# Three-layer compressed interaction network over embeddings with a dense top network

A Trainium2 kernel in raw Bass, and a series of changes to it. Each change is traced through the code, then its result is given.

The kernel gathers 39 embedding rows per example, forms two layers of field interactions and a third as a sum, and feeds the pooled features with dense inputs through a three-matmul top network. It works in 8 blocks of 128 rows; a block has 4 chunks and 16 tiles, and its program is 160 slots, ten PSUM banks of products per tile. PE fills a ring of five banks, ACT scales the even banks into `prod`, DVE accumulates the odd banks into `dve_sum`, GPSIMD folds `prod`, and DVE joins both into `x2`, which PE contracts into `ps_y`. Each of these four engines walks the same slots in its own program order and prepares the layer-0 units of later chunks in between, while SP moves the copies, shifts and diagonals by DMA. Counting semaphores alone order the engines, so each wait names a running total of increments.

## The inputs

The reference program's inputs, by name, type and shape:

~~~text
dense_ctx: float32 [1024, 16]
ids: int32 [1024, 39]
tbl_0: float32 [125000, 16]
tbl_1: float32 [1250, 16]
tbl_2: float32 [1000, 16]
tbl_3: float32 [1250, 16]
tbl_4: float32 [125000, 16]
tbl_5: float32 [12500, 16]
tbl_6: float32 [1250, 16]
tbl_7: float32 [125000, 16]
tbl_8: float32 [1000, 16]
tbl_9: float32 [1250, 16]
tbl_10: float32 [12500, 16]
tbl_11: float32 [1000, 16]
tbl_12: float32 [125000, 16]
tbl_13: float32 [125000, 16]
tbl_14: float32 [1250, 16]
tbl_15: float32 [12500, 16]
tbl_16: float32 [1000, 16]
tbl_17: float32 [125000, 16]
tbl_18: float32 [1250, 16]
tbl_19: float32 [1000, 16]
tbl_20: float32 [12500, 16]
tbl_21: float32 [125000, 16]
tbl_22: float32 [1250, 16]
tbl_23: float32 [1000, 16]
tbl_24: float32 [125000, 16]
tbl_25: float32 [12500, 16]
tbl_26: float32 [1250, 16]
tbl_27: float32 [1250, 16]
tbl_28: float32 [12500, 16]
tbl_29: float32 [12500, 16]
tbl_30: float32 [12500, 16]
tbl_31: float32 [1250, 16]
tbl_32: float32 [1000, 16]
tbl_33: float32 [125000, 16]
tbl_34: float32 [125000, 16]
tbl_35: float32 [125000, 16]
tbl_36: float32 [1250, 16]
tbl_37: float32 [12500, 16]
tbl_38: float32 [125000, 16]
W_top1: float32 [400, 512]
b_top1: float32 [512]
W_top2: float32 [512, 256]
b_top2: float32 [256]
W_top3: float32 [256, 1]
L0_rec_W0: float32 [128, 1521]
L0_rec_b0: float32 [128]
L0_rec_W1: float32 [128, 4992]
L0_rec_b1: float32 [128]
L0_rec_W2: float32 [128, 4992]
L0_rec_b2: float32 [128]
~~~

## The kernel

This version passes the check below.

~~~python
from contextlib import ExitStack
import concourse.bass as bass
from concourse import mybir
F32 = mybir.dt.float32
F32R = mybir.dt.float32r
I32 = mybir.dt.int32
ALU = mybir.AluOpType
ACT = mybir.ActivationFunctionType
AX = mybir.AxisListType
P = 128
B, F, D, H = 1024, 39, 16, 128
N_CIN = 3
DENSE = 16
TOP1, TOP2 = 512, 256
BLOCK_ROWS = 128
BLOCKS = B // BLOCK_ROWS
BLOCK_COLS = BLOCK_ROWS * D
CHUNKS = 4
CHUNK = BLOCK_COLS // CHUNKS
TILES = BLOCK_COLS // P
TPC = TILES // CHUNKS
TILE_ROWS = P // D
COPIES = 3
PAIRS = COPIES * F
UNITS = -(-(F // 2 + 1) // COPIES)
JB = 4
BANKS = -(-F // JB)
T_RING = 5
Z_RING = 4
A_RING = 4
JOIN_AT = (1, 2, 3, 4)
JOINS = len(JOIN_AT)
J1 = F + 1
JPAD = 40
ACT_BANKS = (0, 2, 4, 6, 8)
FIELDS_OF = [min(JB, F - JB * q) for q in range(BANKS)]
DVE_BANKS = tuple(q for q in range(BANKS) if q not in ACT_BANKS)
DVE_UNITS = sum(FIELDS_OF[q] for q in DVE_BANKS)
DVE_ADDS = 4
GP_ADDS = {1: 3, 2: 5, 3: 7}
GP_STEPS = len(GP_ADDS) + 1
DVE_LOW = tuple(range(1, UNITS, 2))
DIAG_RING = 2 * TPC
ETR = 4
Y_AT = [42, 46, 50, 54] + [BANKS * (s + 2) + 1 for s in range(4, TILES)]
L2_FROM, L2_SLOTS, L2_EACH = 17, 20, 2
SLOTS = TILES * BANKS
CHUNK_SLOTS = TPC * BANKS
STEP = 4
Z_AT, Z_HI_AT, Z_LO_AT, SUM_AT = -4, -1, 0, 9
X0_TURN_AT, X0_T_AT, X1_HI_AT, X1_LO_AT = 3, 5, 34, 35
TURN_AT = [2 * CHUNK_SLOTS + x for x in (20, 23, 26, 29)]
GATHER_FROM, GATHER_STEP = 3 * CHUNK_SLOTS + 1, 3
GATHERS_FIRST = -(-(SLOTS - GATHER_FROM) // GATHER_STEP)
def dve_units_before(q):
    return sum(FIELDS_OF[x] for x in DVE_BANKS if x < q)
def low_part_count(chunk, t):
    return (UNITS // 2 if t in DVE_LOW else UNITS - UNITS // 2) * chunk + t // 2 + 1
def act_banks_before(q):
    return sum(1 for x in ACT_BANKS if x < q)
def cin_tower(nc, ids, dense_t, w0_fwd, w0_rev, w1, w2, b0, b1_rows, b2, ident, mask,
              w_top1, w_top1_dense, b_top1, w_top2, b_top2, w_top3, out, tables):
    with ExitStack() as ctx:
        def sb(name, shape, dt=F32):
            return ctx.enter_context(nc.sbuf_tensor(name, shape, dt))
        def bank(name):
            return ctx.enter_context(nc.psum_tensor(name, [P, 512], F32))
        def sem(name):
            return ctx.enter_context(nc.semaphore(name))
        w1_hi = sb("w1_hi", [P, F * H], F32R)
        w1_lo = sb("w1_lo", [P, F * H], F32R)
        w2_sb = sb("w2_sb", [P, F, H])
        w0_hi = sb("w0_hi", [PAIRS, UNITS, H], F32R)
        w0_lo = sb("w0_lo", [PAIRS, UNITS, H], F32R)
        ident_sb = sb("ident_sb", [P, P])
        b0_sb = sb("b0_sb", [P, 1])
        b1_sb = sb("b1_sb", [P, H])
        b2_sb = sb("b2_sb", [P, 1])
        b0_d = sb("b0_d", [P, 1])
        b2_d = sb("b2_d", [P, 1])
        wt1_dense = sb("wt1_dense", [DENSE, TOP1])
        wt3 = sb("wt3", [P, TOP2 // P])
        bt1 = sb("bt1", [P, TOP1 // P])
        bt2 = sb("bt2", [P, TOP2 // P])
        ids_cur = sb("ids_cur", [P, F], I32)
        emb = sb("emb", [P, F * D])
        x0 = sb("x0", [2 * F, BLOCK_COLS])
        x0_copies = sb("x0_copies", [PAIRS, 2, CHUNK])
        x0_shifted = sb("x0_shifted", [PAIRS, A_RING, CHUNK])
        x0_t = sb("x0_t", [P, TILES, JPAD])
        z = sb("z", [PAIRS, Z_RING, CHUNK])
        z_hi = sb("z_hi", [PAIRS, Z_RING, CHUNK], F32R)
        z_lo = sb("z_lo", [PAIRS, Z_RING, CHUNK], F32R)
        x1_hi = sb("x1_hi", [P, BLOCK_COLS], F32R)
        x1_lo = sb("x1_lo", [P, BLOCK_COLS], F32R)
        prod = sb("prod", [P, 2, len(ACT_BANKS), JB * H])
        gp_sum = sb("gp_sum", [P, 2, 2, H])
        dve_sum = sb("dve_sum", [P, 2, 2, H])
        x2 = sb("x2", [P, 4, H])
        x0_diag = sb("x0_diag", [P, DIAG_RING, TILE_ROWS, JPAD])
        y_sb = sb("y_sb", [P, JPAD, BLOCK_ROWS])
        feat = sb("feat", [P, N_CIN, B])
        dense = x0_shifted[0:DENSE, 0:B // CHUNK, :].rearrange("p a n -> p (a n)")
        even = prod[:, 0].rearrange("p a n -> p (a n)")
        wt1 = even[:, 0:N_CIN * TOP1].rearrange("p (n m) -> p n m", n=N_CIN)
        wt2 = even[:, N_CIN * TOP1:N_CIN * TOP1 + TOP1 // P * TOP2].rearrange("p (n m) -> p n m", n=TOP1 // P)
        w2_flat = w2_sb[:, :, :].rearrange("p j h -> p (j h)")
        h1 = w2_flat[:, 0:4 * 512].rearrange("p (m n) -> p m n", m=TOP1 // P)
        h2 = w2_flat[:, 4 * 512:6 * 512].rearrange("p (m n) -> p m n", m=TOP2 // P)
        y_out = w2_flat[0:1, 6 * 512:6 * 512 + B]
        w1_raw = y_sb[:, 0:F, :].rearrange("p j h -> p (j h)")
        raw = prod[:, :, :, :].rearrange("p a b c -> p (a b c)")
        n_w0 = UNITS * H
        w0_fwd_raw = raw[0:PAIRS, 0:n_w0]
        w0_rev_raw = raw[0:PAIRS, n_w0:2 * n_w0]
        ps_t = [bank(f"ps_t{i}") for i in range(T_RING)]
        ps_turn = bank("ps_turn")
        ps_x1 = bank("ps_x1")
        ps_y = bank("ps_y")
        consts_in = sem("consts_in")
        mask_in = sem("mask_in")
        w0_in = sem("w0_in")
        w1_in = sem("w1_in")
        w2_in = sem("w2_in")
        top_in = sem("top_in")
        ids_in = sem("ids_in")
        emb_in = sem("emb_in")
        out_done = sem("out_done")
        w0_folded = sem("w0_folded")
        w0_split = sem("w0_split")
        w1_hi_set = sem("w1_hi_set")
        w1_split = sem("w1_split")
        bias_scaled = sem("bias_scaled")
        emb_turned = sem("emb_turned")
        x0_set = sem("x0_set")
        x0_twice = sem("x0_twice")
        copies_in = [sem(f"copies_in{i}") for i in range(2)]
        shifted_in = [sem(f"shifted_in{i}") for i in range(A_RING)]
        x0_turned = sem("x0_turned")
        x0_t_set = sem("x0_t_set")
        z_set = sem("z_set")
        z_hi_set = sem("z_hi_set")
        z_lo_gp = sem("z_lo_gp")
        z_lo_dve = sem("z_lo_dve")
        z_used = sem("z_used")
        x1_hi_set = sem("x1_hi_set")
        x1_done = sem("x1_done")
        bank_done = sem("bank_done")
        dve_steps = sem("dve_steps")
        act_scaled = sem("act_scaled")
        gp_steps = sem("gp_steps")
        joined = sem("joined")
        diag_in = [sem(f"diag_in{i}") for i in range(2)]
        y_done = sem("y_done")
        y_set = sem("y_set")
        l2_done = sem("l2_done")
        l1_feat_set = sem("l1_feat_set")
        l2_feat_set = sem("l2_feat_set")
        feat0_done = sem("feat0_done")
        top_mm = sem("top_mm")
        top_act = sem("top_act")
        block = ctx.enter_context(nc.Block())
        def z_lo_set(t):
            return z_lo_dve if t in DVE_LOW else z_lo_gp
        def ring_before(chunk, t):
            return (chunk, t - Z_RING) if t >= Z_RING else (chunk - 1, t - Z_RING + UNITS)
        def position(s, q):
            return s * BANKS + q
        def layer0_at(p):
            c, u = p // CHUNK_SLOTS + 1, p % CHUNK_SLOTS
            return [(c // CHUNKS, c % CHUNKS, u), ((c + 1) // CHUNKS, (c + 1) % CHUNKS, u - CHUNK_SLOTS)]
        def layer0_first():
            return [x for u in range(-CHUNK_SLOTS, CHUNK_SLOTS) for x in ((0, u), (1, u - CHUNK_SLOTS))]
        @block.sync
        def _(sp):
            sp.dma_start(ids_cur[:, :], ids[0]).then_inc(ids_in, 16)
            sp.dma_start(ident_sb[:, :], ident).then_inc(consts_in, 16)
            for i in range(DIAG_RING):
                sp.dma_start(x0_diag[:, i], mask).then_inc(mask_in, 16)
            sp.dma_start(b0_sb[:, :], b0).then_inc(consts_in, 16)
            sp.dma_start(b1_sb[:, :], b1_rows).then_inc(consts_in, 16)
            sp.dma_start(b2_sb[:, :], b2).then_inc(consts_in, 16)
            sp.dma_start(w0_fwd_raw, w0_fwd).then_inc(w0_in, 16)
            sp.dma_start(w0_rev_raw, w0_rev).then_inc(w0_in, 16)
            sp.dma_start(w1_raw, w1).then_inc(w1_in, 16)
            sp.dma_start(w2_sb[:, :, :], w2).then_inc(w2_in, 16)
            for t, d in ((wt1_dense[:, :], w_top1_dense), (bt1[:, :], b_top1), (bt2[:, :], b_top2),
                         (wt3[:, :], w_top3)):
                sp.dma_start(t, d).then_inc(top_in, 16)
            def next_ids(k):
                sp.wait_ge(emb_in, 16 * F * k)
                src = ids[k] if isinstance(k, int) else ids[bass.ds(k, 1)].rearrange("a p f -> (a p) f")
                sp.dma_start(ids_cur[:, :], src).then_inc(ids_in, 16)
            def diagonal(k, c):
                chunk = CHUNKS * k + c
                sp.wait_ge(x0_t_set, chunk + 1)
                sp.nop(nofuse=True)
                if not (isinstance(chunk, int) and chunk < 2):
                    sp.wait_ge(y_done, TPC * (chunk - 1))
                for r in range(TILE_ROWS):
                    rows = slice(D * r, D * r + D)
                    sp.dma_start(x0_diag[rows, TPC * (c % 2):TPC * (c % 2 + 1), r, 0:F],
                                 x0_t[rows, TPC * c:TPC * (c + 1), 0:F]).then_inc(diag_in[c % 2], 16)
            def shift(k, c, t):
                n = UNITS * (CHUNKS * k + c) + t
                place = (UNITS * c + t) % A_RING
                if not (isinstance(n, int) and n < A_RING):
                    sp.wait_ge(z_set, n - A_RING + 1)
                for g in range(COPIES):
                    by = min(COPIES * t + g, F // 2)
                    sp.dma_start(x0_shifted[F * g:F * (g + 1), place, :],
                                 x0[by:by + F, CHUNK * c:CHUNK * (c + 1)]).then_inc(shifted_in[place], 16)
            def chunk_inputs(k, c):
                chunk = CHUNKS * k + c
                if c == 0:
                    sp.wait_ge(x0_set, ETR * (k + 1))
                    sp.dma_start(x0[F:2 * F, :], x0[0:F, :]).then_inc(x0_twice, 16)
                if not (isinstance(chunk, int) and chunk < 2):
                    sp.wait_ge(x0_turned, chunk - 1)
                    sp.nop(nofuse=True)
                    sp.wait_ge(z_set, UNITS * (chunk - 1))
                for g in range(COPIES):
                    sp.dma_start(x0_copies[F * g:F * (g + 1), c % 2, :],
                                 x0[0:F, CHUNK * c:CHUNK * (c + 1)]).then_inc(copies_in[c % 2], 16)
                if c == 0:
                    sp.wait_ge(x0_twice, 16 * (k + 1))
                    sp.nop(nofuse=True)
                for t in range(UNITS):
                    shift(k, c, t)
                diagonal(k, c)
            next_ids(1)
            sp.wait_ge(mask_in, 16 * DIAG_RING)
            for c in range(CHUNKS):
                chunk_inputs(0, c)
            next_ids(2)
            chunk_inputs(1, 0)
            with sp.Fori(1, BLOCKS - 2) as k:
                for c in range(1, CHUNKS):
                    chunk_inputs(k, c)
                next_ids(k + 2)
                chunk_inputs(k + 1, 0)
            for c in range(1, CHUNKS):
                chunk_inputs(BLOCKS - 2, c)
            for c in range(CHUNKS):
                chunk_inputs(BLOCKS - 1, c)
            sp.wait_ge(z_set, UNITS * CHUNKS * BLOCKS)
            sp.dma_start(dense, dense_t).then_inc(top_in, 16)
            sp.wait_ge(joined, JOINS * (TILES * BLOCKS - 1))
            sp.dma_start(wt1, w_top1).then_inc(top_in, 16)
            sp.dma_start(wt2, w_top2).then_inc(top_in, 16)
            sp.wait_ge(top_act, 2 * 7)
            sp.dma_start(out.rearrange("b a -> a b"), y_out[:, :]).then_inc(out_done, 16)
            sp.wait_ge(out_done, 16)
        @block.gpsimd
        def _(gp):
            def gather(f):
                gp.indirect_dma_start(emb[:, D * f:D * f + D], None, tables[f],
                                      bass.IndirectOffsetOnAxis(ap=ids_cur[:, f:f + 1], axis=0)).then_inc(emb_in, 16)
            def layer0(k, c, u):
                t, r = divmod(u - Z_LO_AT, STEP)
                if r == 0 and 0 <= t < UNITS and t not in DVE_LOW:
                    n = (k * CHUNKS + c) * UNITS + t
                    b = (c * UNITS + t) % Z_RING
                    gp.wait_ge(z_hi_set, n + 1)
                    if not (isinstance(n, int) and n < Z_RING):
                        gp.wait_ge(z_used, n - Z_RING + 1)
                    gp.tensor_tensor(z_lo[:, b, :], z[:, b, :], z_hi[:, b, :].bitcast(F32),
                                     ALU.subtract).then_inc(z_lo_gp, 1)
            def add(k, s, n, early):
                g = TILES * k + s
                pair = prod[:, s % 2]
                x = list(GP_ADDS).index(n)
                if x > 0:
                    gp.wait_ge(gp_steps, GP_STEPS * g + x)
                gp.wait_ge(act_scaled, len(ACT_BANKS) * g + n + 1)
                gp.tensor_tensor(pair[:, 0, :], pair[:, 0, :], pair[:, n, :], ALU.add).then_inc(gp_steps, 1)
                if x == len(GP_ADDS) - 1:
                    gp.wait_ge(gp_steps, GP_STEPS * g + x + 1)
                    if not (early and s < 2):
                        gp.wait_ge(joined, JOINS * (g - 1))
                    gp.tensor_tensor(gp_sum[:, s % 2].rearrange("p a h -> p (a h)"), pair[:, 0, 0:2 * H],
                                     pair[:, 0, 2 * H:4 * H], ALU.add).then_inc(gp_steps, 1)
            def block_of(k, first, prepares, gathers):
                for p in range(SLOTS):
                    s, q = divmod(p, BANKS)
                    for n, at in GP_ADDS.items():
                        if q == at % BANKS and not (first and p < at):
                            add(k, s - at // BANKS, n, first)
                    for ahead, c, u in layer0_at(p):
                        if ahead == 0 or prepares:
                            layer0(k + ahead, c, u)
                    f, r = divmod(p - GATHER_FROM, GATHER_STEP)
                    if gathers and r == 0 and f >= 0:
                        if f == 0:
                            gp.wait_ge(emb_turned, ETR * (k + 2))
                            gp.wait_ge(ids_in, 16 * (k + 3))
                            gp.nop(nofuse=True)
                        gather(f)
                    f, r = divmod(p, GATHER_STEP)
                    if prepares and r == 0 and f + GATHERS_FIRST < F:
                        if f == 0:
                            gp.nop(nofuse=True)
                        gather(f + GATHERS_FIRST)
            gp.wait_ge(ids_in, 16)
            for f in range(F):
                gather(f)
            for c, u in layer0_first():
                layer0(0, c, u)
            gp.wait_ge(emb_turned, ETR)
            gp.wait_ge(ids_in, 16 * 2)
            for f in range(GATHERS_FIRST):
                gather(f)
            block_of(0, True, True, True)
            with gp.Fori(1, BLOCKS - 2) as k:
                block_of(k, False, True, True)
            block_of(BLOCKS - 2, False, True, False)
            block_of(BLOCKS - 1, False, False, False)
            for n, at in GP_ADDS.items():
                if at >= BANKS:
                    add(BLOCKS - 1, TILES - 1, n, False)
        @block.scalar
        def _(act):
            def turned(k, r):
                if r == 0 and not (isinstance(k, int) and k == 0):
                    act.wait_ge(copies_in[1], 16 * COPIES * (CHUNKS // 2) * k)
                    for place in range(A_RING):
                        act.wait_ge(shifted_in[place], 16 * COPIES * (UNITS * CHUNKS // A_RING) * k)
                act.wait_ge(emb_turned, ETR * k + r + 1)
                act.activation(
                    x0[0:F, :].rearrange("p (b d) -> p d b", d=D)[:, 4 * r:4 * r + 4, :],
                    ps_turn[0:F, :].rearrange("p (d b) -> p d b", d=4), ACT.Copy).then_inc(x0_set, 1)
            def layer0(k, c, u):
                chunk = CHUNKS * k + c
                cols = slice(c * CHUNK, (c + 1) * CHUNK)
                known = isinstance(chunk, int)
                if u == X0_T_AT:
                    act.wait_ge(x0_turned, chunk + 1)
                    if not (known and chunk < CHUNKS):
                        act.wait_ge(dve_steps, DVE_UNITS * TPC * (chunk - CHUNKS + 1))
                        act.wait_ge(diag_in[c % 2], 16 * TILE_ROWS * (2 * k + c // 2 - 1))
                    act.activation(
                        x0_t[:, TPC * c:TPC * (c + 1), 0:F],
                        ps_turn[:, :].rearrange("p (t j) -> p t j", t=TPC)[:, :, 0:F],
                        ACT.Copy).then_inc(x0_t_set, 1)
                t, r = divmod(u - Z_HI_AT, STEP)
                if r == 0 and 0 <= t < UNITS:
                    n = UNITS * chunk + t
                    b = (c * UNITS + t) % Z_RING
                    act.wait_ge(z_set, n + 1)
                    if not (known and n < Z_RING):
                        act.wait_ge(z_used, n - Z_RING + 1)
                        was, tw = ring_before(chunk, t)
                        act.wait_ge(z_lo_set(tw), low_part_count(was, tw))
                    act.activation(z_hi[:, b, :], z[:, b, :], ACT.Copy).then_inc(z_hi_set, 1)
                if u == X1_HI_AT:
                    act.wait_ge(z_used, UNITS * (chunk + 1))
                    if not (known and chunk < CHUNKS):
                        act.wait_ge(bank_done, BANKS * TPC * (chunk - CHUNKS + 1))
                    act.activation(x1_hi[:, cols], ps_x1[:, :], ACT.Identity,
                                   bias=b0_sb[:, 0:1]).then_inc(x1_hi_set, 1)
            def store_y(k, s):
                act.wait_ge(y_done, TILES * k + s + 1)
                act.activation(y_sb[:, :, TILE_ROWS * s:TILE_ROWS * (s + 1)],
                               ps_y[:, 0:TILE_ROWS * JPAD].rearrange("p (b j) -> p j b", j=JPAD),
                               ACT.Copy).then_inc(y_set, 1)
            def cin_features(k):
                act.wait_ge(l2_done, k + 1)
                act.activation(feat[:, 1, bass.ds(BLOCK_ROWS * k, BLOCK_ROWS)], y_sb[:, F, :],
                               ACT.Copy).then_inc(l1_feat_set, 1)
                act.activation(feat[:, 2, bass.ds(BLOCK_ROWS * k, BLOCK_ROWS)], ps_y[:, 0:BLOCK_ROWS],
                               ACT.Identity, bias=b2_d[:, 0:1]).then_inc(l2_feat_set, 1)
            def block_of(k, first, prepares):
                for p in range(SLOTS):
                    s, q = divmod(p, BANKS)
                    g = TILES * k + s
                    if q in ACT_BANKS:
                        n = ACT_BANKS.index(q)
                        if n == 0 and (s >= 2 or not first):
                            act.wait_ge(gp_steps, GP_STEPS * (g - 1))
                        if n == DVE_ADDS and (s >= 2 or not first):
                            act.wait_ge(joined, JOINS * (g - 2) + 2)
                        act.wait_ge(bank_done, BANKS * g + q + 1)
                        for x in range(JB):
                            j = JB * q + x
                            ins = act.activation(prod[:, s % 2, n, H * x:H * (x + 1)],
                                                 ps_t[(BANKS * s + q) % T_RING][:, H * x:H * (x + 1)],
                                                 ACT.Copy, scale=x0_t[:, s, j:j + 1])
                        ins.then_inc(act_scaled, 1)
                    if p - 1 + SLOTS in Y_AT and not first:
                        store_y(k - 1, Y_AT.index(p - 1 + SLOTS))
                    if p == L2_FROM + L2_SLOTS and not first:
                        cin_features(k - 1)
                    if p - 1 in Y_AT:
                        if p - 1 == Y_AT[0] and not first:
                            act.wait_ge(l1_feat_set, k)
                        store_y(k, Y_AT.index(p - 1))
                    for ahead, c, u in layer0_at(p):
                        if ahead == 0 or prepares:
                            layer0(k + ahead, c, u)
                    if prepares and p - 2 in TURN_AT:
                        turned(k + 1, TURN_AT.index(p - 2))
            act.wait_ge(w0_in, 16 * 2)
            act.wait_ge(w0_folded, 1)
            act.activation(w0_hi[:, :, :].rearrange("p t h -> p (t h)"), w0_fwd_raw, ACT.Copy).then_inc(w0_split, 1)
            act.wait_ge(consts_in, 16 * 4)
            act.activation(b0_d[:, :], b0_sb[:, :], ACT.Copy, scale=float(D)).then_inc(bias_scaled, 1)
            act.activation(b2_d[:, :], b2_sb[:, :], ACT.Copy, scale=float(D)).then_inc(bias_scaled, 1)
            act.wait_ge(w1_in, 16)
            act.activation(w1_hi[:, :], w1_raw, ACT.Copy).then_inc(w1_hi_set, 1)
            act.wait_ge(bias_scaled, 2)
            for r in range(ETR):
                turned(0, r)
            for c, u in layer0_first():
                layer0(0, c, u)
            act.wait_ge(w1_split, 1)
            act.wait_ge(w0_split, 2)
            block_of(0, True, True)
            with act.Fori(1, BLOCKS - 1) as k:
                block_of(k, False, True)
            block_of(BLOCKS - 1, False, False)
            for s in range(TILES):
                if Y_AT[s] >= SLOTS:
                    store_y(BLOCKS - 1, s)
            cin_features(BLOCKS - 1)
            for half in range(2):
                for m in range(TOP1 // P):
                    act.wait_ge(top_mm, 7 * half + m + 1)
                    if m == 0 and half == 1:
                        act.wait_ge(top_mm, 6)
                    act.activation(h1[:, m, :], ps_t[m][:, :], ACT.Relu, bias=bt1[:, m:m + 1]).then_inc(top_act, 1)
                for m in range(TOP2 // P):
                    act.wait_ge(top_mm, 7 * half + 5 + m)
                    act.activation(h2[:, m, :], (ps_turn, ps_x1)[m][:, :], ACT.Relu,
                                   bias=bt2[:, m:m + 1]).then_inc(top_act, 1)
                act.wait_ge(top_mm, 7 * half + 7)
                act.activation(y_out[:, 512 * half:512 * half + 512], ps_y[0:1, :], ACT.Copy).then_inc(top_act, 1)
        @block.vector
        def _(dve):
            def layer0(k, c, u):
                chunk = CHUNKS * k + c
                cols = slice(c * CHUNK, (c + 1) * CHUNK)
                known = isinstance(chunk, int)
                t, r = divmod(u - Z_AT, STEP)
                if r == 0 and 0 <= t < UNITS:
                    n = UNITS * chunk + t
                    b = (c * UNITS + t) % Z_RING
                    if t == 0:
                        dve.wait_ge(copies_in[c % 2], 16 * COPIES * (2 * k + c // 2 + 1))
                    if not (known and n < Z_RING):
                        was, tw = ring_before(chunk, t)
                        dve.wait_ge(z_lo_set(tw), low_part_count(was, tw))
                    place = (UNITS * c + t) % A_RING
                    fills = UNITS * CHUNKS // A_RING * k + (UNITS * c + t) // A_RING + 1
                    dve.wait_ge(shifted_in[place], 16 * COPIES * fills)
                    dve.tensor_tensor(z[:, b, :], x0_shifted[:, place, :], x0_copies[:, c % 2, :],
                                      ALU.mult).then_inc(z_set, 1)
                t, r = divmod(u - Z_LO_AT, STEP)
                if r == 0 and t in DVE_LOW:
                    n = UNITS * chunk + t
                    b = (c * UNITS + t) % Z_RING
                    dve.wait_ge(z_hi_set, n + 1)
                    if not (known and n < Z_RING):
                        dve.wait_ge(z_used, n - Z_RING + 1)
                    dve.tensor_tensor(z_lo[:, b, :], z[:, b, :], z_hi[:, b, :].bitcast(F32),
                                      ALU.subtract).then_inc(z_lo_dve, 1)
                if u == X1_LO_AT:
                    dve.wait_ge(x1_hi_set, chunk + 1)
                    dve.scalar_tensor_tensor(x1_lo[:, cols], ps_x1[:, :], b0_sb[:, 0:1], x1_hi[:, cols].bitcast(F32),
                                             ALU.add, ALU.subtract).then_inc(x1_done, 1)
                    dve.tensor_reduce(feat[:, 0, bass.ds(BLOCK_ROWS * k + CHUNK // D * c, CHUNK // D)],
                                      ps_x1[:, :].rearrange("p (b d) -> p b d", d=D), AX.X,
                                      ALU.add).then_inc(x1_done, 1)
            def join(k, s, step, early):
                g = TILES * k + s
                mine = dve_sum[:, s % 2].rearrange("p a h -> p (a h)")
                if step == 0:
                    dve.wait_ge(dve_steps, DVE_UNITS * (g + 1))
                    dve.wait_ge(act_scaled, len(ACT_BANKS) * g + DVE_ADDS + 1)
                else:
                    dve.wait_ge(joined, JOINS * g + step)
                if step < 2:
                    dve.tensor_tensor(mine, mine, prod[:, s % 2, DVE_ADDS, 2 * H * step:2 * H * (step + 1)],
                                      ALU.add).then_inc(joined, 1)
                elif step == 2:
                    dve.wait_ge(gp_steps, GP_STEPS * (g + 1))
                    dve.tensor_tensor(mine, mine, gp_sum[:, s % 2].rearrange("p a h -> p (a h)"),
                                      ALU.add).then_inc(joined, 1)
                else:
                    if not early:
                        dve.wait_ge(y_done, g - 3)
                    dve.tensor_tensor(x2[:, s % 4, :], dve_sum[:, s % 2, 0, :], dve_sum[:, s % 2, 1, :],
                                      ALU.add).then_inc(joined, 1)
            def block_of(k, first, prepares):
                for p in range(SLOTS):
                    s, q = divmod(p, BANKS)
                    g = TILES * k + s
                    if q in DVE_BANKS:
                        if q == DVE_BANKS[0] and s % TPC == 0:
                            dve.wait_ge(x0_t_set, CHUNKS * k + s // TPC + 1)
                        for x in range(FIELDS_OF[q]):
                            n = dve_units_before(q) + x
                            j = JB * q + x
                            mine = dve_sum[:, s % 2, n % 2, :]
                            t_j = ps_t[(BANKS * s + q) % T_RING][:, H * x:H * (x + 1)]
                            if n >= 2:
                                dve.wait_ge(dve_steps, DVE_UNITS * g + n - 1)
                            elif n == 0 and (s >= 2 or not first):
                                dve.wait_ge(joined, JOINS * (g - 1))
                            if x == 0:
                                dve.wait_ge(bank_done, BANKS * g + q + 1)
                            if n == 1:
                                dve.tensor_scalar(mine, t_j, x0_t[:, s, j:j + 1], None, ALU.mult).then_inc(dve_steps, 1)
                            else:
                                dve.scalar_tensor_tensor(mine, t_j, x0_t[:, s, j:j + 1], b1_sb[:, :] if n == 0 else mine,
                                                         ALU.mult, ALU.add).then_inc(dve_steps, 1)
                    if q in JOIN_AT and s > 0:
                        join(k, s - 1, JOIN_AT.index(q), first and s - 1 < 4)
                    if q in JOIN_AT and s == 0 and not first:
                        join(k - 1, TILES - 1, JOIN_AT.index(q), False)
                    for ahead, c, u in layer0_at(p):
                        if ahead == 0 or prepares:
                            layer0(k + ahead, c, u)
            dve.wait_ge(w0_in, 16 * 2)
            dve.tensor_tensor(w0_fwd_raw, w0_fwd_raw, w0_rev_raw, ALU.add).then_inc(w0_folded, 1)
            dve.wait_ge(w0_split, 1)
            dve.tensor_tensor(w0_lo[:, :, :].rearrange("p t h -> p (t h)"), w0_fwd_raw,
                              w0_hi[:, :, :].rearrange("p t h -> p (t h)").bitcast(F32),
                              ALU.subtract).then_inc(w0_split, 1)
            dve.wait_ge(w1_hi_set, 1)
            dve.tensor_tensor(w1_lo[:, :], w1_raw, w1_hi[:, :].bitcast(F32), ALU.subtract).then_inc(w1_split, 1)
            dve.wait_ge(consts_in, 16 * 4)
            for c, u in layer0_first():
                layer0(0, c, u)
            block_of(0, True, True)
            with dve.Fori(1, BLOCKS - 1) as k:
                block_of(k, False, True)
            block_of(BLOCKS - 1, False, False)
            for step in range(JOINS):
                join(BLOCKS - 1, TILES - 1, step, False)
            dve.wait_ge(x1_done, 2 * CHUNKS * BLOCKS)
            dve.wait_ge(bias_scaled, 2)
            dve.tensor_scalar(feat[:, 0, :], feat[:, 0, :], b0_d[:, 0:1], None, ALU.add).then_inc(feat0_done, 1)
        @block.tensor
        def _(pe):
            def turn(k, r):
                if r == 0:
                    if not (isinstance(k, int) and k == 0):
                        pe.wait_ge(x0_t_set, CHUNKS * k)
                    pe.wait_ge(emb_in, 16 * F * (k + 1))
                else:
                    pe.wait_ge(x0_set, ETR * k + r)
                pe.nop(nofuse=True)
                for x in range(4):
                    ins = pe.transpose(ps_turn[0:F, BLOCK_ROWS * x:BLOCK_ROWS * (x + 1)],
                                       emb[:, :].rearrange("p (j d) -> p d j", d=D)[:, 4 * r + x, :],
                                       ident_sb[:, :])
                ins.then_inc(emb_turned, 1)
            def layer0(k, c, u):
                chunk = CHUNKS * k + c
                known = isinstance(chunk, int)
                if u == X0_TURN_AT:
                    if c == 0:
                        pe.wait_ge(x0_set, ETR * (k + 1))
                    else:
                        pe.wait_ge(x0_t_set, chunk)
                    pe.wait_ge(copies_in[c % 2], 16 * COPIES * (2 * k + c // 2 + 1))
                    for t in range(TPC):
                        ins = pe.transpose(ps_turn[:, P * t:P * t + PAIRS], x0_copies[:, c % 2, P * t:P * (t + 1)],
                                           ident_sb[0:PAIRS, 0:PAIRS])
                    ins.then_inc(x0_turned, 1)
                t, r = divmod(u - SUM_AT, STEP)
                if r == 0 and 0 <= t < UNITS:
                    n = UNITS * chunk + t
                    b = (c * UNITS + t) % Z_RING
                    if t == 0 and not (known and chunk == 0):
                        pe.wait_ge(x1_done, 2 * chunk)
                    pe.wait_ge(z_lo_set(t), low_part_count(chunk, t))
                    pe.matmul(ps_x1[:, :], w0_hi[:, t, :], z_hi[:, b, :], start=(t == 0), stop=False)
                    pe.matmul(ps_x1[:, :], w0_lo[:, t, :], z_hi[:, b, :], start=False, stop=False)
                    pe.matmul(ps_x1[:, :], w0_hi[:, t, :], z_lo[:, b, :], start=False,
                              stop=(t == UNITS - 1)).then_inc(z_used, 1)
            def sum_over_d(k, s):
                g = TILES * k + s
                c = s // TPC
                if s % TPC == 0:
                    pe.wait_ge(diag_in[c % 2], 16 * TILE_ROWS * (2 * k + c // 2 + 1))
                if s > 0:
                    pe.wait_ge(y_set, g)
                elif not (isinstance(k, int) and k == 0):
                    pe.wait_ge(l2_feat_set, k)
                pe.wait_ge(joined, JOINS * (g + 1))
                pe.matmul(ps_y[:, 0:TILE_ROWS * JPAD], x2[:, s % 4, :],
                          x0_diag[:, s % DIAG_RING].rearrange("p b j -> p (b j)"), start=True, stop=True).then_inc(y_done, 1)
            def layer2(k, j):
                if j == 0:
                    pe.wait_ge(y_set, TILES * (k + 1))
                ins = pe.matmul(ps_y[:, 0:BLOCK_ROWS], w2_sb[:, j, :], y_sb[:, j, :], start=(j == 0), stop=(j == F - 1))
                if j == F - 1:
                    ins.then_inc(l2_done, 1)
            def block_of(k, first, prepares):
                for p in range(SLOTS):
                    s, q = divmod(p, BANKS)
                    g = TILES * k + s
                    if q == 0 and s % TPC == 0:
                        pe.wait_ge(x1_done, 2 * (CHUNKS * k + s // TPC) + 1)
                    if not (first and p < T_RING):
                        so, qo = divmod(p - T_RING, BANKS)
                        go = TILES * k + so
                        if qo in ACT_BANKS:
                            pe.wait_ge(act_scaled, len(ACT_BANKS) * go + act_banks_before(qo) + 1)
                        else:
                            pe.wait_ge(dve_steps, DVE_UNITS * go + dve_units_before(qo + 1))
                    w = FIELDS_OF[q] * H
                    ps = ps_t[p % T_RING][:, 0:w]
                    cols = slice(P * s, P * (s + 1))
                    js = slice(JB * H * q, JB * H * q + w)
                    pe.matmul(ps, x1_hi[:, cols], w1_hi[:, js], start=True, stop=False)
                    pe.matmul(ps, x1_hi[:, cols], w1_lo[:, js], start=False, stop=False)
                    pe.matmul(ps, x1_lo[:, cols], w1_hi[:, js], start=False, stop=True).then_inc(bank_done, 1)
                    if p + SLOTS in Y_AT and not first:
                        sum_over_d(k - 1, Y_AT.index(p + SLOTS))
                    if p in Y_AT:
                        sum_over_d(k, Y_AT.index(p))
                    if not first and L2_FROM <= p < L2_FROM + L2_SLOTS:
                        for j in range(L2_EACH * (p - L2_FROM), min(F, L2_EACH * (p - L2_FROM + 1))):
                            layer2(k - 1, j)
                    for ahead, c, u in layer0_at(p):
                        if ahead == 0 or prepares:
                            layer0(k + ahead, c, u)
                    if prepares and p in TURN_AT:
                        turn(k + 1, TURN_AT.index(p))
            pe.wait_ge(consts_in, 16 * 4)
            for r in range(ETR):
                turn(0, r)
            pe.wait_ge(w0_split, 2)
            for c, u in layer0_first():
                layer0(0, c, u)
            pe.wait_ge(w1_split, 1)
            block_of(0, True, True)
            pe.wait_ge(w2_in, 16)
            with pe.Fori(1, BLOCKS - 1) as k:
                block_of(k, False, True)
            block_of(BLOCKS - 1, False, False)
            for s in range(TILES):
                if Y_AT[s] >= SLOTS:
                    sum_over_d(BLOCKS - 1, s)
            for j in range(F):
                layer2(BLOCKS - 1, j)
            pe.wait_ge(top_in, 16 * 7)
            pe.wait_ge(feat0_done, 1)
            pe.wait_ge(l2_feat_set, BLOCKS)
            for half in range(2):
                rows = slice(512 * half, 512 * half + 512)
                for m in range(TOP1 // P):
                    if half == 0:
                        pe.wait_ge(dve_steps, DVE_UNITS * TILES * BLOCKS)
                        pe.wait_ge(act_scaled, len(ACT_BANKS) * TILES * BLOCKS)
                    else:
                        pe.wait_ge(top_act, m + 1)
                    for n in range(N_CIN):
                        pe.matmul(ps_t[m][:, :], wt1[:, n, P * m:P * (m + 1)], feat[:, n, rows], start=(n == 0), stop=False)
                    pe.matmul(ps_t[m][:, :], wt1_dense[:, P * m:P * (m + 1)], dense[:, rows], start=False,
                              stop=True).then_inc(top_mm, 1)
                for m in range(TOP2 // P):
                    pe.wait_ge(top_act, 7 * half + TOP1 // P)
                    for n in range(TOP1 // P):
                        ins = pe.matmul((ps_turn, ps_x1)[m][:, :], wt2[:, n, P * m:P * (m + 1)], h1[:, n, :],
                                        start=(n == 0), stop=(n == TOP1 // P - 1))
                    ins.then_inc(top_mm, 1)
                pe.wait_ge(top_act, 7 * half + 6)
                for n in range(TOP2 // P):
                    ins = pe.matmul(ps_y[0:1, :], wt3[:, n:n + 1], h2[:, n, :], start=(n == 0), stop=(n == TOP2 // P - 1))
                ins.then_inc(top_mm, 1)
def _pair_layout(w, reverse):
    import numpy as np
    o = np.zeros((COPIES, F, UNITS, H), w.dtype)
    j = np.arange(F)
    for t in range(UNITS):
        for g in range(COPIES):
            s = COPIES * t + g
            if s > F // 2 or (reverse and s == 0):
                continue
            k = (j + s) % F
            o[g, :, t, :] = (w[:, k, j] if reverse else w[:, j, k]).T
    return o.reshape(PAIRS, UNITS * H)
def kernel(**inputs):
    import numpy as np
    import concourse.bacc as _bacc
    from concourse import mybir as _mybir
    from concourse.bass_utils import run_bass_kernel_spmd as _run
    a = {n: np.asarray(v) for n, v in inputs.items()}
    mask = np.zeros((P, TILE_ROWS, JPAD), np.float32)
    for p in range(P):
        mask[p, p // D, F] = 1.0
    arrays = {
        "ids": a["ids"].reshape(BLOCKS, BLOCK_ROWS, F),
        "dense_t": a["dense_ctx"].T,
        "w0_fwd": _pair_layout(a["L0_rec_W0"].reshape(H, F, F), False),
        "w0_rev": _pair_layout(a["L0_rec_W0"].reshape(H, F, F), True),
        "w1": a["L0_rec_W1"].reshape(H, F, H).transpose(2, 1, 0).reshape(H, F * H),
        "w2": a["L0_rec_W2"].reshape(H, F, H).transpose(2, 1, 0),
        "b0": a["L0_rec_b0"].reshape(H, 1),
        "b1_rows": np.broadcast_to(a["L0_rec_b1"], (P, H)),
        "b2": a["L0_rec_b2"].reshape(H, 1),
        "ident": np.eye(P, dtype=np.float32),
        "mask": mask,
        "w_top1": a["W_top1"][:N_CIN * H].reshape(N_CIN, H, TOP1).transpose(1, 0, 2),
        "w_top1_dense": a["W_top1"][N_CIN * H:],
        "b_top1": a["b_top1"].reshape(TOP1 // P, P).T,
        "w_top2": a["W_top2"].reshape(TOP1 // P, P, TOP2).transpose(1, 0, 2),
        "b_top2": a["b_top2"].reshape(TOP2 // P, P).T,
        "w_top3": a["W_top3"].reshape(TOP2 // P, P).T,
    }
    for f in range(F):
        arrays[f"tbl_{f}"] = a[f"tbl_{f}"]
    nc = _bacc.Bacc("TRN2", target_bir_lowering=False, num_devices=1)
    args, maps = {}, {}
    for n, v in arrays.items():
        v = np.ascontiguousarray(v)
        maps[f"in_{n}"] = v
        args[n] = nc.dram_tensor(f"in_{n}", v.shape, _mybir.dt.from_np(v.dtype), kind="ExternalInput").ap()
    tables = [args.pop(f"tbl_{f}") for f in range(F)]
    out = nc.dram_tensor("out_0", (B, 1), _mybir.dt.float32, kind="ExternalOutput").ap()
    cin_tower(nc, **args, out=out, tables=tables)
    return _run(nc, [maps], core_ids=[0]).results[0]["out_0"]
~~~

## The check

Each version is built for the chip and then run in the instruction-level simulator with its race detector on. The run must end, and the outputs must be finite and agree with the reference within bounds. A version can fail by a data race (a PSUM bank conflict among them), a semaphore race, a deadlock, NaN or inf, wrong values, a read of memory that it has not written, or a refusal by the build. The simulator fills memory that was never written with NaN and refuses most reads of bytes that still belong to an earlier tile.

## Change 1, to the kernel above

~~~diff
--- before.py
+++ after.py
@@ -28,7 +28,7 @@
 T_RING = 5
 Z_RING = 4
 A_RING = 4
-JOIN_AT = (1, 2, 3, 4)
+JOIN_AT = (1, 3, 5, 7)
 JOINS = len(JOIN_AT)
 J1 = F + 1
 JPAD = 40
@@ -42,15 +42,15 @@
 DVE_LOW = tuple(range(1, UNITS, 2))
 DIAG_RING = 2 * TPC
 ETR = 4
-Y_AT = [42, 46, 50, 54] + [BANKS * (s + 2) + 1 for s in range(4, TILES)]
-L2_FROM, L2_SLOTS, L2_EACH = 17, 20, 2
+Y_AT = [42, 46, 50, 55] + [BANKS * (s + 2) + 4 for s in range(4, TILES)]
+L2_FROM, L2_SLOTS, L2_EACH = 19, 20, 2
 SLOTS = TILES * BANKS
 CHUNK_SLOTS = TPC * BANKS
-STEP = 4
-Z_AT, Z_HI_AT, Z_LO_AT, SUM_AT = -4, -1, 0, 9
-X0_TURN_AT, X0_T_AT, X1_HI_AT, X1_LO_AT = 3, 5, 34, 35
-TURN_AT = [2 * CHUNK_SLOTS + x for x in (20, 23, 26, 29)]
-GATHER_FROM, GATHER_STEP = 3 * CHUNK_SLOTS + 1, 3
+STEP = 5
+Z_AT, Z_HI_AT, Z_LO_AT, SUM_AT = -8, -5, -4, 4
+X0_TURN_AT, X0_T_AT, X1_HI_AT, X1_LO_AT = 1, 3, 35, 36
+TURN_AT = [2 * CHUNK_SLOTS + x for x in (7, 11, 15, 19)]
+GATHER_FROM, GATHER_STEP = 3 * CHUNK_SLOTS - 8, 3
 GATHERS_FIRST = -(-(SLOTS - GATHER_FROM) // GATHER_STEP)
 def dve_units_before(q):
     return sum(FIELDS_OF[x] for x in DVE_BANKS if x < q)
@@ -486,6 +486,7 @@
                     dve.tensor_tensor(mine, mine, gp_sum[:, s % 2].rearrange("p a h -> p (a h)"),
                                       ALU.add).then_inc(joined, 1)
                 else:
+                    dve.wait_ge(joined, 2 * g + 1)
                     if not early:
                         dve.wait_ge(y_done, g - 3)
                     dve.tensor_tensor(x2[:, s % 4, :], dve_sum[:, s % 2, 0, :], dve_sum[:, s % 2, 1, :],
~~~

The change respaces the join, the layer-0 units, the transposes, the gathers and the layer-2 slots, and adds a `joined` wait before the `x2` add. Two things are to be checked: whether each `Z_RING` place of `z`, `z_hi` and `z_lo` is rewritten only after its last reader, and whether `turn` at its new slots waits only on `x0_t_set` counts that ACT can reach from work PE has already issued.

For unit n the DVE rewrites `z` after `z_lo_set(tw)` reaches `low_part_count(was, tw)`, and `ring_before` names unit n-4. That subtract reads `z` and had itself awaited `z_hi_set`, so both readers of the place are done. ACT rewrites `z_hi` after the same count and after `z_used` n-3, which counts unit n-4's matmuls; both writers of `z_lo` await `z_used` n-3 too. Unit t has its matmuls at 5t+4 and `z_hi` at 5t-5, so unit t-4 of the same chunk is multiplied at 5t-16, eleven slots ahead; for t below 4 the place's last unit is t+3 of the chunk before, at 5t-21, sixteen slots ahead. The places are safe and the waits reachable.

`turn(k + 1, 0)` runs at slot 87 and awaits `x0_t_set` 4(k+1). The last of those copies is chunk 3's, at ACT slot 83, fed by PE's transposes at 81. ACT needs banks only through slot 82, which PE has issued. Later turns at 91, 95 and 99 await `x0_set` from ACT slots 89, 93 and 97.

The added `joined` wait for 2g+1 lies below the 4g+3 already awaited, so it cannot block.

Verdict: it passes the check.

Result: the version passed the check.

## Change 2, on top of change 1

~~~diff
--- before.py
+++ after.py
@@ -48,8 +48,8 @@
 CHUNK_SLOTS = TPC * BANKS
 STEP = 5
 Z_AT, Z_HI_AT, Z_LO_AT, SUM_AT = -8, -5, -4, 4
-X0_TURN_AT, X0_T_AT, X1_HI_AT, X1_LO_AT = 1, 3, 35, 36
-TURN_AT = [2 * CHUNK_SLOTS + x for x in (7, 11, 15, 19)]
+X0_TURN_AT, X0_T_AT, X1_HI_AT, X1_LO_AT = 6, 8, 35, 36
+TURN_AT = [2 * CHUNK_SLOTS + x for x in (13, 17, 21, 25)]
 GATHER_FROM, GATHER_STEP = 3 * CHUNK_SLOTS - 8, 3
 GATHERS_FIRST = -(-(SLOTS - GATHER_FROM) // GATHER_STEP)
 def dve_units_before(q):
@@ -486,7 +486,6 @@
                     dve.tensor_tensor(mine, mine, gp_sum[:, s % 2].rearrange("p a h -> p (a h)"),
                                       ALU.add).then_inc(joined, 1)
                 else:
-                    dve.wait_ge(joined, 2 * g + 1)
                     if not early:
                         dve.wait_ge(y_done, g - 3)
                     dve.tensor_tensor(x2[:, s % 4, :], dve_sum[:, s % 2, 0, :], dve_sum[:, s % 2, 1, :],
~~~

The change moves the `x0_copies` transposes, the `x0_t` copies and the embedding transposes to later slots, and removes one `joined` wait from the last step of `join`. Two things are to be checked: whether another wait still orders the `x2` add after the writes of `dve_sum`, and whether each `x0_t_set` wait in `turn` can be met without a bank that PE issues later.

The `x2` add is step 3 of `join`, and for every step other than 0 the line `dve.wait_ge(joined, JOINS * g + step)` runs first. `JOINS` is 4, so step 3 awaits 4g+3: all joins of earlier tiles and the three additions into `dve_sum` for tile g. Step 0 had awaited `dve_steps` 19(g+1), which counts the accumulations themselves. The removed wait asked for 2g+1, never more than 4g+3. The add stays ordered after every write it reads.

`turn(k + 1, 0)` now stands at PE slot 93 and awaits `x0_t_set` 4(k+1). Chunk 3 supplies the last increment at ACT slot 88, from transposes PE issues at slot 86. Before that copy ACT scales bank 88, and PE issued bank 88 five slots ahead of the turn. The count is reachable.

The remaining turns at 97, 101 and 105 await `x0_set` from ACT slots 95, 99 and 103. GPSIMD's gather at 112 awaits `emb_turned` from slot 105, and the next block's transposes at 126 await `x0_set` from ACT slot 107. None needs a later PE slot.

Verdict: it passes the check.

Result: the version passed the check.

## Change 3, to the kernel above

~~~diff
--- before.py
+++ after.py
@@ -28,7 +28,7 @@
 T_RING = 5
 Z_RING = 4
 A_RING = 4
-JOIN_AT = (1, 2, 3, 4)
+JOIN_AT = (1, 3, 5, 7)
 JOINS = len(JOIN_AT)
 J1 = F + 1
 JPAD = 40
@@ -42,7 +42,7 @@
 DVE_LOW = tuple(range(1, UNITS, 2))
 DIAG_RING = 2 * TPC
 ETR = 4
-Y_AT = [42, 46, 50, 54] + [BANKS * (s + 2) + 1 for s in range(4, TILES)]
+Y_AT = [40, 44, 48, 55] + [BANKS * (s + 2) + 5 for s in range(4, TILES)]
 L2_FROM, L2_SLOTS, L2_EACH = 17, 20, 2
 SLOTS = TILES * BANKS
 CHUNK_SLOTS = TPC * BANKS
@@ -148,6 +148,7 @@
         bank_done = sem("bank_done")
         dve_steps = sem("dve_steps")
         act_scaled = sem("act_scaled")
+        pairs_added = sem("pairs_added")
         gp_steps = sem("gp_steps")
         joined = sem("joined")
         diag_in = [sem(f"diag_in{i}") for i in range(2)]
~~~

The change spreads the four join steps over every second slot, moves the `sum_over_d` slots in `Y_AT`, and declares a semaphore `pairs_added` that nothing uses. Two things are to be checked: whether every `joined` wait on ACT, GPSIMD, DVE and PE can be met at the new join slots, and whether the last `store_y` of a block precedes the `layer2` matmuls that reuse `ps_y` and read `y_sb`.

Tile g's four joins now run at DVE slots 10g+11, 10g+13, 10g+15 and 10g+17. ACT at slot 10g+8 awaits `JOINS * (g - 2) + 2`, complete at DVE slot 10g-7. GPSIMD's last step at 10g+7 and the DVE's first unit at 10g+1 await `JOINS * (g - 1)`, complete at 10g-3. PE's sums stand at 40, 44, 48, 55 and then 10s+25, while joins end at 10s+17, so each sum has its `x2`. The join that reuses an `x2` place awaits the sum of four tiles before and runs at 10s+57. Each count comes from an earlier slot.

`Y_AT[15]` is 175, so PE issues a block's last sum at slot 15 of the next block and ACT stores it at slot 16. `layer2` begins at slot 17 and first awaits `y_set` of `TILES * (k + 1)`, which includes that store. It ends at slot 36, ACT copies `ps_y` out at 37, and the next sum at 40 awaits `l2_feat_set`. The buffers change hands in order.

`pairs_added` is declared with no wait and no increment.

Verdict: it passes the check.

Result: the version passed the check.

## Change 4, on top of change 2

~~~diff
--- before.py
+++ after.py
@@ -49,7 +49,7 @@
 STEP = 5
 Z_AT, Z_HI_AT, Z_LO_AT, SUM_AT = -8, -5, -4, 4
 X0_TURN_AT, X0_T_AT, X1_HI_AT, X1_LO_AT = 6, 8, 35, 36
-TURN_AT = [2 * CHUNK_SLOTS + x for x in (13, 17, 21, 25)]
+TURN_AT = [2 * CHUNK_SLOTS + x for x in (7, 11, 15, 19)]
 GATHER_FROM, GATHER_STEP = 3 * CHUNK_SLOTS - 8, 3
 GATHERS_FIRST = -(-(SLOTS - GATHER_FROM) // GATHER_STEP)
 def dve_units_before(q):
~~~

The change moves the four embedding transposes of the next block six slots earlier through `TURN_AT` and leaves `X0_TURN_AT` and `X0_T_AT` alone. Two things are to be checked: whether the `x0_t_set` count that `turn` awaits at `r == 0` is reached without a `bank_done` from a later PE slot, and whether `turned` overwrites `x0` only after its `copies_in` and `shifted_in` transfers have ended.

In block 0 PE reaches slot 87, issues that slot's bank and enters `turn(1, 0)`, whose `pe.wait_ge(x0_t_set, CHUNKS * k)` asks for 4. Chunk 0's copy was made in `layer0_first`, chunk 1's at ACT slot 8 and chunk 2's at slot 48: three increments. The fourth is chunk 3's, at slot 80 + `X0_T_AT` = 88. Its transposes are not missing, since PE issued them at slot 86.

Slot 88 has s = 8 and q = 8, and 8 is in `ACT_BANKS`. ACT's loop therefore reaches `act.wait_ge(bank_done, BANKS * g + q + 1)`, a wait for 89, before `layer0` makes the copy. Through slot 87 PE has issued 88 banks, and the 89th stands behind the turn in PE's program. PE awaits ACT's copy, ACT awaits PE's bank, and neither advances.

`turned` itself sits at ACT slot 89 and guards `x0` by count: 96 on `copies_in[1]` and 336 on each of the four `shifted_in`, every such transfer of block 0. That place is in order but lies beyond the stop. The program deadlocks in its first block.

Verdict: it deadlocks.

Result: the version deadlocked.

~~~text
DeadlockException: Deadlock detected!
simulate(): machine quiescent with 14 timeline(s) still parked — deadlock:
  Core 0: PE waits for ACT, ACT waits for PE.
  The program has branches, so an instruction said to be still to come may never run.
  Core 0: PE is stuck at I-9825 (EventSemaphore, just before kernel.py:554): x0_t_set (Sem124) is 3 and must be >= 4. ACT I-3047 (Activation, kernel.py:341) would add 1, but comes 4 instructions after I-3042, where ACT is stuck; 8 more instructions would add to it.
  Core 0: ACT is stuck at I-3042
~~~
